# A change to a kernel

A Trainium2 kernel in raw Bass. Each change is traced through the code before it is run; then its result is given, and at the end why.

## The inputs

The reference program's inputs, by name, type and shape:

~~~text
x: float32 [8, 256, 256]
ctx_1024: float32 [8, 256, 256]
fside_Bx1xSxS2_0: float32 [8, 1, 256, 256]
L0_attn_in_proj_w: float32 [256, 1288]
L0_attn_conv_weight: float32 [768, 1, 4]
L0_attn_conv_bias: float32 [768]
L0_attn_dt_bias: float32 [8]
L0_attn_A_log: float32 [8]
L0_attn_D_param: float32 [8]
L0_attn_norm_weight: float32 [512]
L0_attn_out_proj_w: float32 [512, 256]
L0_xattn_Wq: float32 [1024, 256]
L0_xattn_Wk: float32 [1024, 256]
L0_xattn_Wv: float32 [1024, 256]
L0_xattn_Wo: float32 [256, 1024]
L0_ffn_g1: float32 [256]
L0_ffn_g2: float32 [256]
L0_ffn_wq: float32 [256, 256]
L0_ffn_wk: float32 [256, 64]
L0_ffn_wv: float32 [256, 64]
L0_ffn_wo: float32 [256, 256]
L0_ffn_gate: float32 [256, 4]
L0_ffn_w1: float32 [4, 256, 768]
L0_ffn_w2: float32 [4, 768, 256]
L0_ffn_w3: float32 [4, 256, 768]
~~~

## The kernel

This version passes the check below. Parts that the changes do not touch are left out, as marked.

~~~python
from contextlib import ExitStack
import numpy as np
import concourse.bass as bass
from concourse import mybir
F32 = mybir.dt.float32
I32 = mybir.dt.int32
FR = mybir.dt.float32r
ALU = mybir.AluOpType
ACT = mybir.ActivationFunctionType
AX_X = mybir.AxisListType.X
P = 128
B, S, D = 8, 256, 256
# ... lines 13 to 18 left out
DI, NST, NH, HD, TAPS = 512, 128, 8, 64, 4
XT = DI // P
CT = XT + 2
PROJ = 2 * DI + 2 * NST + NH
# ... lines 23 to 27 left out
AH, AKV, AD = 16, 4, 16
# ... lines 29 to 36 left out
C_ID, C_UPTO, C_AFTER, C_CAUSAL, C_ROW, C_LOW = 0, 128, 256, 384, 640, 644
# ... lines 38 to 126 left out
def keep_busy(pe, bank, K, n):
    for _ in range(n):
        pe.matmul(bank[:].rearrange("p (a b) -> p a b", b=P), K["identr"][:],
                  K["identr"][:].unsqueeze(1).to_broadcast([P, GN // P, P]), start=True, stop=True)
def part_high(act, out, psum, scale=None):
    if scale is None:
        return act.activation(out, psum, ACT.Copy)
    return act.activation(out, psum, ACT.Identity, scale=scale)
def part_low(dve, out, psum, high, scale=None):
    return dve.scalar_tensor_tensor(out=out, in0=psum, scalar=1.0 if scale is None else scale,
# ... lines 137 to 144 left out
def load_weights(nc, ctx, I, W, RAWS, K, XN, ps, stored):
# ... lines 146 to 151 left out
    with ExitStack() as own:
        st, mv, rstd, nt = (own.enter_context(nc.sbuf_tensor(f"w_{n}", shape, F32)) for n, shape in
# ... lines 154 to 173 left out
        def _(act):
            act.dma_start(K["const"][:], I["const"][:, 0:C_N]).then_inc(s["const_in"], 16)
            for n in ("rope", "taps", "tapb", "nw", "g1", "g2", "dtb", "alog", "dpar"):
                act.dma_start(K[n][:], I[n]).then_inc(s["small_in"], 16)
            act.wait_ge(s["win_conv_in"], 16)
            act.activation(high[:, :, CONV], raw[:, :, CONV], ACT.Copy).then_inc(s["win_high"], 1)
            act.wait_ge(s["win_gate_in"], 16)
            act.activation(high[:, :, GATE], raw[:, :, GATE], ACT.Copy).then_inc(s["win_high"], 1)
            act.wait_ge(s["const_in"], 16)
            act.activation(K["identr"][:], K["const"][:, C_ID:C_ID + P], ACT.Copy).then_inc(s["identity_rounded"], 1)
            act.wait_ge(s["small_in"], 144)
            act.activation(K["alog"][:], K["alog"][:], ACT.Exp).then_inc(s["alog_exp"], 1)
            for k in range(KD):
                act.wait_ge(s["x_turned"], k + 1)
                part_high(act, K["uh"][:, k, :], ps[k][:]).then_inc(s["x_high"], 1)
        @block.vector
        def _(dve):
            ch = Chain(dve, s["chain"])
            dve.wait_ge(s["x_in"], 16)
            normed(dve, ch, xn, XN, st, mv, rstd, nt, s["x_normed"])
            for i, cols in enumerate((CONV, GATE)):
                dve.wait_ge(s["win_high"], i + 1)
                dve.tensor_tensor(low[:, :, cols], raw[:, :, cols], high[:, :, cols].bitcast(F32),
                                  ALU.subtract).then_inc(s["win_low"], 1)
            for k in range(KD):
                dve.wait_ge(s["x_high"], k + 1)
                part_low(dve, K["ul"][:, k, :], ps[k][:], K["uh"][:, k, :]).then_inc(s["x_low"], 1)
            dve.wait_ge(s["alog_exp"], 1)
            dve.tensor_scalar(K["A"][:], K["alog"][:], -1.0, None, ALU.mult).then_inc(s["constants_ready"], 1)
            dve.tensor_scalar(K["taps"][:], K["taps"][:], 0.5, None, ALU.mult).then_inc(s["constants_ready"], 1)
            dve.tensor_scalar(K["tapb"][:], K["tapb"][:], 0.5, None, ALU.mult).then_inc(s["constants_ready"], 1)
            dve.tensor_scalar(K["nw"][:], K["nw"][:], float(DI) ** 0.5, None, ALU.mult).then_inc(s["constants_ready"], 1)
            ch.sync()
    return s
def project_values(pe, bank, n, context, W):
    t, half = n // 2, n % 2
    for k in range(KD):
        ins = split_matmul(pe, bank[:], [x[:, k, t * P:(t + 1) * P] for x in context],
                           [w[:, k, half * 512:(half + 1) * 512] for w in W["wv"]], k == 0, k == KD - 1)
    return ins
def gate_logits(pe, bank, K, W, ready):
    (hh, hl), gate = K["h"], W["gate"]
    for t in range(GT):
        for k in range(KD):
            ins = split_matmul(pe, bank[:, t * NE:(t + 1) * NE], [x[:, k, t * P:(t + 1) * P] for x in (hh, hl)],
                               [w[:, k, :] for w in gate], k == 0, k == KD - 1)
    ins.then_inc(ready, 1)
def stage_mamba(nc, ctx, g, I, W, RAWS, K, XN, XG, CX, ps, s, w, last):
    with ExitStack() as own:
        def sb(name, shape, dt=F32):
            return own.enter_context(nc.sbuf_tensor(f"a_{name}{g}", shape, dt))
        xs = sb("xs", [P, CT, GN])
        context_high, context_low = K["context"]
        yh, yl = sb("yh", [P, GT, XT, P], FR), sb("yl", [P, GT, XT, P], FR)
        y = sb("y", [P, 2, DI])
        st, nt = sb("st", [P, GT, 6]), sb("nt", [P, 3, GT])
        uh, ul = K["uh"], K["ul"]
        cv, th = sb("cv", [P, 3, GN]), sb("th", [P, 2, GN])
        zg = sb("zg", [P, GT, DI])
        dtf = th[0:NH, 1, :]
        v, r, e, den, zz, z2, acc, dt, a = (sb(n, [P, GT, NH]) for n in "v r e den zz z2 acc dt a".split())
        av = sb("av", [P, 2, NH, P])
        lm = sb("lm", [P, 2, NH, P])
        gm = sb("gm", [P, 2, P])
        g01 = sb("g01", [P, P])
        dec = sb("dec", [P, GT, NH])
        xd = sb("xd", [P, 2, DI])
        xdd = sb("xdd", [P, DI])
        yo, sq = cv[:, 0, :], th[:, 0, :]
        ss, rs, rstd = sb("ss", [P, GT]), sb("rs", [P, GT]), sb("rstd", [P, GT])
        T, J, DB, YO, SM = ps[0:2], ps[2:4], ps[4:6], ps[6], ps[7]
        ZB = (YO, DB[1], T[1], DB[0])
        OUT = (*DB, SM, YO)
        ident = K["const"][:, C_ID:C_ID + P]
# ... lines 248 to 253 stand in the diff
        @block.sync
        def _(sp):
            sp.dma_start(CX[0][:], I["ctxT"][g]).then_inc(s["next_ctx"], 16)
            sp.dma_start(CX[1][:], I["mask"][g]).then_inc(s["next_mask"], 16)
            sp.wait_ge(s["x_times_dt"], 1)
            clear(sp, last)
            sp.wait_ge(s["next_ctx"], 16)
            sp.wait_ge(s["next_mask"], 16)
        @block.gpsimd
        def _(pool):
            ch = Chain(pool, s["rates_chain"])
            if g == 0:
                for k in range(XT):
                    for j in range(P // HD):
                        h, c = k * (P // HD) + j, slice(j * HD, (j + 1) * HD)
                        ins = pool.tensor_scalar(K["dd"][:, k, c], K["const"][:, C_ID + j * HD:C_ID + (j + 1) * HD],
                                                 K["dpar"][:, h:h + 1], None, ALU.mult)
                ins.then_inc(w["diagonal_set"], 1)
            pool.wait_ge(s["den_inverted"], 1)
            ch.link(pool.tensor_tensor(zz[:], e[:], den[:], ALU.mult))
            ch.link(pool.tensor_tensor(z2[:], zz[:], zz[:], ALU.mult))
            ch.link(pool.tensor_scalar(acc[:], z2[:], 1.0 / 15, None, ALU.mult))
            for m in (13, 11, 9, 7, 5, 3):
                ch.link(pool.tensor_scalar(acc[:], acc[:], 1.0 / m, None, ALU.add))
                ch.link(pool.tensor_tensor(acc[:], acc[:], z2[:], ALU.mult))
            ch.link(pool.tensor_scalar(acc[:], acc[:], 1.0, 2.0, ALU.add, ALU.mult))
# ... lines 280 to 285 stand in the diff
        @block.tensor
        def _(pe):
            def dt_projection():
                for k in range(KD):
                    ins = split_matmul(pe, SM[0:NH, :], [w[:, k, PROJ - NH:PROJ] for w in W["win"]],
                                       (uh[:, k, :], ul[:, k, :]), k == 0, k == KD - 1)
                ins.then_inc(s["dt_projected"], 1)
            def turn_dt():
                pe.wait_ge(s["dt_copied"], 1)
                for t in range(GT):
                    ins = pe.transpose(SM[:, t * NH:(t + 1) * NH], dtf[:, t * P:(t + 1) * P], ident[0:NH, 0:NH])
                ins.then_inc(s["dt_turned"], 1)
            dt_projection()
            for n in range(CT):
                if n >= 2:
                    pe.wait_ge(s["conv_done"], n - 1)
                w0 = DI + ORDER[n] * P
                for k in range(KD):
                    ins = split_matmul(pe, J[n % 2][:], [w[:, k, w0:w0 + P] for w in W["win"]],
                                       (uh[:, k, :], ul[:, k, :]), k == 0, k == KD - 1)
                ins.then_inc(s["conv_projected"], 1)
                if n == 0:
                    turn_dt()
                elif n <= GT:
                    t = n - 1
                    for k in range(KD):
                        ins = split_matmul(pe, ZB[t][:], (uh[:, k, t * P:(t + 1) * P], ul[:, k, t * P:(t + 1) * P]),
                                           [w[:, k, 0:DI] for w in W["win"]], k == 0, k == KD - 1)
                    ins.then_inc(s["z_projected"], 1)
            if g:
                gate_logits(pe, T[0], K, W, s["logits_ready"])
            def front(t):
# ... lines 318 to 324 stand in the diff
                if t >= 2:
                    pe.wait_ge(s["x_times_dt"], t - 1)
                for k in range(XT):
                    ins = pe.transpose(T[t % 2][:, k * P:(k + 1) * P], xs[:, k, t * P:(t + 1) * P], ident)
                ins.then_inc(s["x_turned"], 1)
                if t == 0:
                    pe.wait_ge(s["decay_rates"], 1)
                else:
                    pe.wait_ge(s["small_bank_read"], t)
                pe.matmul(SM[:, 0:P], xs[:, XT, t * P:(t + 1) * P], xs[:, XT + 1, t * P:(t + 1) * P], start=True, stop=True)
                if c:
                    pe.matmul(SM[:, P:2 * P], xs[:, XT, (t - 1) * P:t * P], xs[:, XT + 1, t * P:(t + 1) * P],
# ... lines 337 to 343 stand in the diff
                    elif i == 0:
                        pe.wait_ge(s["z_gated"], GT)
                    ins = pe.matmul(bank[:], after, av[:, t % 2, i * HH:(i + 1) * HH, :], start=True, stop=True)
                    ins.then_inc(s["decay_sums_half"], 1)
                pe.wait_ge(s["decay_sums_half"], 2 * t + 2)
                pe.sem_inc(s["decay_sums"], 1)
            def mid(t):
                if t >= 2:
                    pe.wait_ge(s["y_gated"], t - 1)
                if g == 0 and t == 0:
                    pe.wait_ge(w["diagonal_set"], 1)
                for k in range(XT):
                    pe.matmul(J[t % 2][:, k * P:(k + 1) * P], xs[:, k, t * P:(t + 1) * P], K["dd"][:, k, :], start=k == 0, stop=False)
                pe.wait_ge(s["scores_decayed"], t + 1)
                for h in range(NH):
                    ins = pe.matmul(J[t % 2][:, h * HD:(h + 1) * HD], lm[:, t % 2, h, :], xd[:, t % 2, h * HD:(h + 1) * HD],
                                    start=False, stop=h == NH - 1)
                ins.then_inc(s["y_product"], 1)
                if t % QT:
                    pe.wait_ge(s["x_decayed"], t // QT + 1)
                    if t // QT:
                        pe.wait_ge(s["state_part"], t // QT)
                    pe.matmul(YO[:], g01[:], xdd[:], start=True, stop=True).then_inc(s["state_product"], 1)
            def turn(t):
                pe.wait_ge(s["y_gated"], t + 1)
                pe.wait_ge(s["x_times_dt"], min(t + 3, GT))
                if t >= 2:
                    pe.wait_ge(s["y_low"], t - 1)
                for k in range(XT):
                    ins = pe.transpose(T[t % 2][:, k * P:(k + 1) * P], y[:, t % 2, k * P:(k + 1) * P], ident)
                ins.then_inc(s["y_turned"], 1)
            def project(t):
                pe.wait_ge(s["y_low"], t + 1)
                if t == 2:
                    pe.wait_ge(s["small_bank_read"], GT)
                for k in range(XT):
                    ins = split_matmul(pe, OUT[t][:, 0:D], (yh[:, t, k, :], yl[:, t, k, :]),
                                       [w[:, k, :] for w in W["wout"]], k == 0, k == XT - 1)
                ins.then_inc(s["out_projected"], 1)
            for i in range(GT + 1):
                if i < GT:
                    front(i)
                if i >= 1:
                    mid(i - 1)
                if i >= 2:
                    turn(i - 2)
            if g == 0:
                pe.wait_ge(w["mamba_low"], 1)
            project(0)
            turn(GT - 1)
            for t in range(1, GT):
                project(t)
            pe.wait_ge(s["context_low"], 1)
            if g == 0:
                pe.wait_ge(w["mamba_low"], 3)
            for n in range(4):
                ins = project_values(pe, (*T, *J)[n], n, [x[:].rearrange("p (k n) -> p k n", k=KD) for x in K["context"]], W)
            ins.then_inc(s["v_projected"], 1)
            pe.wait_ge(s["v_projected"], 1)
        @block.scalar
# ... lines 404 to 409 stand in the diff
                    act.wait_ge(s["conv_projected"], n + 1)
                    if n >= 3:
                        act.wait_ge(s["conv_silu"], n - 2)
                    act.activation(cv[:, n % 3, :], J[n % 2][:], ACT.Identity, bias=K["tapb"][:, f:f + 1],
                                   scale=K["taps"][:, f, TAPS - 1:TAPS]).then_inc(s["conv_begun"], 1)
                if g and n == CT:
                    act.wait_ge(s["logits_ready"], 1)
                    act.activation(K["logits"][:, (g - 1) * GT:g * GT, :], T[0][:, 0:GT * NE].rearrange("p (t e) -> p t e", e=NE),
                                   ACT.Copy).then_inc(s["logits_copied"], 1)
                if n == 1:
                    act.wait_ge(s["minus_abs_dt"], 1)
                    act.activation(e[:], e[:], ACT.Exp).then_inc(s["exp_dt"], 1)
                if n >= 1:
                    act.wait_ge(s["conv_done"], n)
                    act.activation(xs[:, ORDER[n - 1], :], cv[:, (n - 1) % 3, :], ACT.Silu, scale=2.0).then_inc(s["conv_silu"], 1)
                if 2 <= n < GT + 2:
                    t = n - 2
                    act.wait_ge(s["z_projected"], t + 1)
                    act.activation(zg[:, t, :], ZB[t][:], ACT.Silu).then_inc(s["z_gated"], 1)
            def high(t):
                act.wait_ge(s["y_turned"], t + 1)
                part_high(act, yh[:, t].rearrange("p k n -> p (k n)"), T[t % 2][:]).then_inc(s["y_high"], 1)
            def squares(t):
                act.wait_ge(s["y_gated"], t + 1)
# ... lines 434 to 453 stand in the diff
                for j, bank in enumerate(DB):
                    act.wait_ge(s["decay_sums_half"], 2 * t + j + 1)
                    act.activation(lm[:, t % 2, j * HH:(j + 1) * HH, :], bank[:], ACT.Exp).then_inc(s["decays_exp"], 1)
                act.wait_ge(s["small_bank_read"], t + 1)
                act.activation(dec[:, t, :], dec[:, t, :], ACT.Exp).then_inc(s["chunk_decays_exp"], 1)
                if t + 2 < GT:
                    masks(t + 2)
                for i in range(2 * t, min(2 * t + 2, len(SPLIT))):
                    split_high(i)
                if t >= 2:
                    squares(t - 2)
                    high(t - 2)
            squares(GT - 2)
            high(GT - 2)
            act.wait_ge(s["next_ctx"], 16)
            act.wait_ge(s["y_product"], GT)
            act.activation(context_high[:], CX[0][:].rearrange("p k n -> p (k n)"), ACT.Copy).then_inc(s["context_high"], 1)
            squares(GT - 1)
            high(GT - 1)
        @block.vector
        def _(dve):
            ch = Chain(dve, s["chain"])
            def convolve(n):
                f = ORDER[n]
                dve.wait_ge(s["conv_begun"], n + 1)
                out = cv[:, n % 3, :].rearrange("p (b l) -> p b l", b=2)
                src = J[n % 2][:].rearrange("p (b l) -> p b l", b=2)
                for k in range(1, TAPS):
                    if k > 1:
                        ch.sync()
                    ins = dve.scalar_tensor_tensor(out=out[:, :, k:], in0=src[:, :, 0:S - k],
                                                   scalar=K["taps"][:, f, TAPS - 1 - k:TAPS - k], in1=out[:, :, k:],
                                                   op0=ALU.mult, op1=ALU.add)
                    if k < TAPS - 1:
                        ch.then(ins)
                ins.then_inc(s["conv_done"], 1)
            def split_low(i):
                n, k = SPLIT[i]
                dve.wait_ge(w["mamba_high"], i + 1)
                dve.tensor_tensor(piece_of(W[n][1], n, k, SIZE[n]), piece_of(RAWS[n], n, k, SIZE[n]),
                                  piece_of(W[n][0], n, k, SIZE[n]).bitcast(F32), ALU.subtract).then_inc(w["mamba_low"], 1)
            convolve(0)
            dve.wait_ge(s["dt_turned"], 1)
            ch.link(dve.tensor_tensor(v[:], SM[:, 0:GT * NH].rearrange("p (t h) -> p t h", t=GT),
                                      K["dtb"][:].unsqueeze(1).to_broadcast([P, GT, NH]), ALU.add))
            ch.link(dve.tensor_scalar(r[:], v[:], 0.0, None, ALU.max))
            dve.scalar_tensor_tensor(out=e[:], in0=r[:], scalar=-2.0, in1=v[:], op0=ALU.mult,
                                     op1=ALU.add).then_inc(s["minus_abs_dt"], 1)
            convolve(1)
            dve.wait_ge(s["exp_dt"], 1)
            ch.link(dve.tensor_scalar(den[:], e[:], 2.0, None, ALU.add))
            dve.reciprocal(den[:], den[:]).then_inc(s["den_inverted"], 1)
            for n in range(2, CT):
                convolve(n)
            def heads(ap):
                return ap.rearrange("p (h d) -> p h d", h=NH)
            def wide(ap):
                return ap.unsqueeze(2).to_broadcast([P, NH, HD])
            def front(t):
                c = t % QT
                dve.wait_ge(s["chunk_scores"], t + 1)
                ch.link(dve.tensor_tensor(gm[:, t % 2, :], SM[:, 0:P], upto, ALU.mult))
                if c:
                    if t // QT:
                        dve.wait_ge(s["state_product"], t // QT)
                    ch.link(dve.tensor_copy(g01[:], SM[:, P:2 * P]))
                dve.tensor_copy(dec[:, t, :], SM[:, 2 * P:2 * P + NH]).then_inc(s["small_bank_read"], 1)
                if t >= 2:
                    dve.wait_ge(s["y_product"], t - 1)
                dve.tensor_tensor(heads(xd[:, t % 2, :]), heads(T[t % 2][:]), wide(dt[:, t, :]), ALU.mult).then_inc(s["x_times_dt"], 1)
            def decays(t):
                dve.wait_ge(s["decays_exp"], 2 * t + 2)
                dve.tensor_tensor(lm[:, t % 2], lm[:, t % 2], gm[:, t % 2, :].unsqueeze(1).to_broadcast([P, NH, P]),
                                  ALU.mult).then_inc(s["scores_decayed"], 1)
                if t % QT:
                    dve.wait_ge(s["chunk_decays_exp"], t)
                    dve.wait_ge(s["x_times_dt"], t)
# ... lines 531 to 553 left out
            for i in range(GT + 1):
                if i < GT:
                    if i == 0:
# ... lines 557 to 562 left out
                        dve.wait_ge(s["decay_rates"], 1)
# ... lines 564 to 587 left out
def stage_cross(nc, ctx, g, W, RAWS, K, XN, XG, CX, KL, ps, s, w, last):
    with ExitStack() as own:
# ... lines 590 to 665 left out
        def _(pe):
            def project_v(n):
                bank = (PJ, *S3)[n % 4]
                pe.wait_ge(s["v_placed_by_scalar"], n - 3)
                project_values(pe, bank, n, c, W).then_inc(s["v_projected"], 1)
# ... lines 671 to 787 left out
        def _(act):
            def place_v(n):
                t, half, bank = n // 2, n % 2, (PJ, *S3)[n % 4]
                if n >= 4:
                    act.wait_ge(s["v_projected"], n - 3)
                act.activation(va[:, t, half * 8:half * 8 + 8, 0:XD], bank[:].rearrange("p (h d) -> p h d", h=8),
                               ACT.Copy).then_inc(s["v_placed_by_scalar"], 1)
            def place(j, which):
                act.wait_ge(s["qk_projected"], projected(j, which))
                if which == 0:
                    if j >= 2:
                        act.wait_ge(s["scores_ready"], 4 * (j - 1))
                    for hp, r in enumerate(own_rows):
                        ins = act.activation(qst[r, j % 2, hp, :], bank_of(j, which)[r, :], ACT.Copy)
                    ins.then_inc(s["q_high"], 1)
                else:
# ... lines 804 to 806 left out
                    act.activation(kh[:], bank_of(j, which)[:], ACT.Copy).then_inc(s["k_high"], 1)
            def high(i):
# ... lines 809 to 811 left out
                act.activation(heads(0, i % GT), TB[i][:].rearrange("p (k n) -> p k n", k=4), ACT.Copy).then_inc(s["heads_high"], 1)
# ... lines 813 to 825 left out
            for n in range(NHD):
                for qt in range(QT):
                    act.wait_ge(s["scores_masked"], 2 * n + qt + 1)
                    act.activation(pp[:, n % 3, qt, :], pp[:, n % 3, qt, :], ACT.Exp, bias=nm[:, n % 4, qt:qt + 1],
                                   scale=-1.0).then_inc(s["probs_exp"], 1)
                if n % 2:
# ... lines 832 to 834 left out
                    act.activation(pt[:, 0, :], T2[0][:], ACT.Copy).then_inc(s["probs_placed_by_scalar"], 1)
                if next_projection(n - 1):
                    place(*next_projection(n - 1))
                if n % 4 == 3 and n // 4 < len(SPLIT):
# ... lines 839 to 841 left out
                    act.activation(piece_of(W[name][0], name, k, SIZE[name]), piece_of(RAWS[name], name, k, SIZE[name]),
                                   ACT.Copy).then_inc(w["cross_high"], 1)
# ... lines 844 to 848 left out
        def _(dve):
            ch = Chain(dve, s["chain"])
            def place_v(n):
                t, half, bank = n // 2, n % 2, (PJ, *S3)[n % 4]
                dve.wait_ge(s["v_projected"], n - 3)
                dve.tensor_copy(va[:, t, half * 8:half * 8 + 8, 0:XD],
                                bank[:].rearrange("p (h d) -> p h d", h=8)).then_inc(s["v_placed_by_vector"], 1)
            def masked(n):
# ... lines 857 to 860 left out
                for qt in range(QT):
                    dve.tensor_tensor_reduce(out=pp[:, n % 3, qt, :], in0=S3[n % 3][:, qt * S:(qt + 1) * S],
                                             in1=mask[:, b * QT + qt, :], scale=-1.0, scalar=3e38, op0=ALU.add,
# ... lines 864 to 929 left out
def stage_attention(nc, ctx, g, I, W, K, XN, XG, RAW, rows_of, ps, s, weights_in, last):
    weights, at_rows, at_out = rows_of
    with ExitStack() as own:
# ... lines 933 to 943 left out
        rstd, scale = roots[:, 0], roots[:, 1]
# ... lines 945 to 1028 left out
        def _(pe):
            keep_busy(pe, OB[1], K, 16)
            transposes_in(pe, xr, ident, TB, KD, s["y_normed"], s["y_turned"])
            keep_busy(pe, OB[1], K, 10)
# ... lines 1033 to 1120 left out
            keep_busy(pe, OB[1], K, 8)
# ... lines 1122 to 1124 left out
            keep_busy(pe, BB, K, 6)
# ... lines 1126 to 1164 left out
            for hf in range(2):
                if hf:
                    keep_busy(pe, OB[1], K, 12)
                pe.wait_ge(s["h_normed"], QT * (hf + 1))
                turn_half(hf, xr, TB[1 - hf], s["h_turned"])
            if g < NG - 1:
                keep_busy(pe, OB[1], K, 10)
        @block.scalar
        def _(act):
# ... lines 1174 to 1176 left out
            def split(t):
# ... lines 1178 to 1180 left out
                act.activation(ks[:, t, :, 0, :], k, ACT.Copy).then_inc(s["qk_high"], 1)
                act.activation(qs[:, t, :, 0, :], q, ACT.Copy).then_inc(s["qk_high"], 1)
            def copy_k(hf):
                act.wait_ge(s["k_turned"], hf + 1)
                act.activation(kT[:, cols(hf)], KB[hf][:, 0:QT * P], ACT.Copy).then_inc(s["k_copied"], 1)
            def mask_first(hf, r):
                act.wait_ge(s["first_q_built"], hf + 1)
                act.activation(qv[:, 0, r, cols(hf)], QB[hf][:, 0:QT * P], ACT.Copy, scale=rows(r)).then_inc(s["first_masked"], 1)
            def place_first_q(hf):
                act.wait_ge(s["first_q_built"], hf + 1)
                act.activation(first_q(hf), QB[hf][:, 0:QT * P], ACT.Copy).then_inc(s["first_q_placed"], 1)
            def place_first_kv(hf):
                act.wait_ge(s["first_kv_built"], hf + 1)
                act.activation(kv[:, 0, :, cols(hf)], VB[hf][:].rearrange("p (c n) -> p c n", c=2),
                               ACT.Copy).then_inc(s["first_kv_placed"], 1)
            def built(i):
                m, what = i // 3 + 1, i % 3
                act.wait_ge(s["built_ready"], i + 1)
                if what == 0:
                    act.wait_ge(s["q_masked"], 2 * (REP - FIRST) + REP * (m - 1))
                    ins = act.activation(qb, BB[:], ACT.Copy)
                else:
                    if m >= 2:
                        act.wait_ge(s["scores_ready"], PER * (m - 1))
                    ins = act.activation(kv[:, m % 2, what - 1, :], BB[:], ACT.Copy)
# ... lines 1206 to 1220 left out
            for n in range(NHD + 1):
                if n < NHD:
                    act.wait_ge(s["scores_masked"], 2 * n + 1)
                    act.activation(pp[:, n % 4, 0:P], pp[:, n % 4, 0:P], ACT.Exp, bias=nm[:, n % 4, 0:1],
                                   scale=-1.0).then_inc(s["probs_exp"], 1)
                    act.wait_ge(s["scores_masked"], 2 * n + 2)
                    act.activation(pp[:, n % 4, P:NB * P], pp[:, n % 4, P:NB * P], ACT.Exp, bias=nm[:, n % 4, 1:2],
                                   scale=-1.0).then_inc(s["probs_exp"], 1)
                if n >= 1 and n % 2:
# ... lines 1230 to 1233 left out
                    act.activation(pt[:, place % 4, :], TB[place % 2][:, 0:NB * P], ACT.Copy).then_inc(s["probs_placed_by_scalar"], 1)
# ... lines 1235 to 1259 left out
        def _(dve):
# ... lines 1261 to 1266 left out
            for t in range(GT):
                dve.tensor_scalar(xr[:, t, :], XG[:, t, :], mv[:, t, 0:1], scale[:, t:t + 1],
# ... lines 1269 to 1293 left out
            def masked(n):
# ... lines 1295 to 1297 left out
                for qt in range(QT):
                    w = slice(qt * P, qt * P + (qt + 1) * P)
                    dve.tensor_tensor_reduce(out=pp[:, n % 4, w], in0=SB[n % 3][:, w], in1=causal[:, (QT - 1 - qt) * P:QT * P],
                                             scale=-AD ** -0.5, scalar=3e38, op0=ALU.add, op1=ALU.min,
# ... lines 1302 to 1384 left out
def stage_experts(nc, ctx, I, K, W, RAW, normed_rows, out, at_stage, ps, s, stored):
    with ExitStack() as own:
# ... lines 1387 to 1405 left out
        ids, which = sb("ids", [P, SW], I32), sb("which", [P, SW], I32)
# ... lines 1407 to 1417 left out
        upto, after = K["const"][:, C_UPTO:C_UPTO + P], K["const"][:, C_AFTER:C_AFTER + P]
# ... lines 1419 to 1469 left out
        def _(pe):
# ... lines 1471 to 1473 left out
            pe.matmul(SUMS[:, 0:NT * NE], upto, chosen, start=True, stop=True)
            pe.matmul(SUMS[:, NT * NE:2 * NT * NE], upto, chosen, start=True, stop=False)
# ... lines 1476 to 1546 left out
        def _(act):
            act.wait_ge(s["logits_ready"], 1)
            act.activation(lg[:, NT - GT:NT, :], LG[:, 0:GT * NE].rearrange("p (t e) -> p t e", e=NE),
                           ACT.Copy).then_inc(s["logits_copied"], 1)
# ... lines 1551 to 1554 left out
            for i in range(len(PIECES)):
                act.activation(piece(wh, i), piece(RAW, i), ACT.Copy).then_inc(s["weights_high"], 1)
                if i == 5:
                    act.wait_ge(s["chosen"], 2)
                    act.activation(ch_[:], comb[:], ACT.Copy).then_inc(s["weights_rounded"], 1)
# ... lines 1560 to 1564 left out
            for n in range(SLOTS + 1):
                if n < SLOTS:
                    act.wait_ge(s["up_first"], n + 1)
                    act.activation(th[:, n % 2, 0:MID], UA[:], ACT.Tanh, scale=0.5).then_inc(s["first_tanh"], 1)
                if n:
# ... lines 1570 to 1572 left out
                    act.activation(hh[:, (n - 1) % 2, 0:4].rearrange("p a b -> p (a b)"), HT0[:], ACT.Copy).then_inc(s["hidden_high"], 1)
                    act.wait_ge(s["hidden_turned"], 2 * n)
                    act.activation(hh[:, (n - 1) % 2, 4:HT].rearrange("p a b -> p (a b)"), HT1[:, 0:END],
                                   ACT.Copy).then_inc(s["hidden_high"], 1)
                if n < SLOTS:
                    act.wait_ge(s["up_last"], n + 1)
                    act.activation(th[:, n % 2, MID:HID], UB[:, 0:END], ACT.Tanh, scale=0.5).then_inc(s["last_tanh"], 1)
# ... lines 1580 to 1582 left out
        def _(dve):
# ... lines 1584 to 1634 left out
                ch.link(dve.tensor_tensor(begin[:, e + 1:e + 2], begin[:, e:e + 1], tiles[:, e:e + 1], ALU.add))
            ch.then(dve.tensor_tensor(tmp[:], slotf[:], tiles[:].unsqueeze(1).to_broadcast([P, NT, NE]), ALU.is_lt))
            ch.link(dve.tensor_tensor(slotf[:], slotf[:], begin[:, 0:NE].unsqueeze(1).to_broadcast([P, NT, NE]), ALU.add))
            ch.link(dve.tensor_tensor(slotf[:], slotf[:], tmp[:], ALU.mult))
            shape = [P, NT, SW]
            numbers = iota[:, 1:SW + 1]
            dve.wait_ge(s["weights_rounded"], 1)
            ch.link(dve.tensor_tensor(cl_[:], comb[:], ch_[:].bitcast(F32), ALU.subtract))
            for e in range(NE):
                if e >= 2:
                    dve.wait_ge(s["lists_ready"], e - 1)
                ch.then(dve.tensor_tensor(in_slot[:], numbers.unsqueeze(1).to_broadcast(shape),
                                          slotf[:, :, e].unsqueeze(2).to_broadcast(shape), ALU.is_equal))
                ch.link(dve.tensor_tensor(in_row[:, e % 2], iota.unsqueeze(1).to_broadcast([P, NT, P]),
                                          rowf[:, :, e].unsqueeze(2).to_broadcast([P, NT, P]), ALU.is_equal))
                for i, v in enumerate((tok, ch_[:, :, e].bitcast(F32), cl_[:, :, e].bitcast(F32))):
                    ch.then(dve.tensor_tensor(marks[:, e % 2, :, i * SW:(i + 1) * SW], in_slot[:],
                                              v.unsqueeze(2).to_broadcast(shape), ALU.mult))
                ch.sync()
                dve.sem_inc(s["positions_ready"], 1)
            ch.link(dve.tensor_scalar(whichf[:], numbers, begin[:, 1:2], None, ALU.is_ge))
            for e in range(2, NE):
                ch.link(dve.scalar_tensor_tensor(out=whichf[:], in0=numbers, scalar=begin[:, e:e + 1], in1=whichf[:],
                                                 op0=ALU.is_ge, op1=ALU.add))
            ch.then(dve.tensor_copy(which[:], whichf[:]))
            ch.then(dve.tensor_scalar(past[:], numbers, begin[:, NE:NE + 1], tok[:, 0:1], ALU.is_ge, ALU.mult))
            dve.wait_ge(s["lists_ready"], NE)
            ch.link(dve.tensor_copy(ws[:], LIST[:, SW:2 * SW]))
            ch.then(dve.tensor_tensor(ws[:], ws[:], LIST[:, 2 * SW:3 * SW], ALU.add))
            ch.link(dve.tensor_tensor(idf[:], past[:], LIST[:, 0:SW], ALU.add))
            ch.link(dve.tensor_copy(ids[:], idf[:]))
            dve.sem_inc(s["slots_ready"], 1)
            def x_low(n):
                dve.wait_ge(s["x_high"], KD * (n + 1))
                for k in range(KD):
                    part_low(dve, xl[:, n % 2, k], XB[:, k * P:(k + 1) * P], xh[:, n % 2, k],
                             K["g2"][:, k:k + 1]).then_inc(s["x_low"], 1)
            def silu(n, bank, cols, tanh, done):
                dve.wait_ge(tanh, n + 1)
                dve.scalar_tensor_tensor(out=th[:, n % 2, cols], in0=th[:, n % 2, cols], scalar=1.0, in1=bank,
                                         op0=ALU.add, op1=ALU.mult).then_inc(done, 1)
            def gated(n, bank, cols, silu_, done):
                dve.wait_ge(silu_, n + 1)
                dve.tensor_tensor(p3[:, n % 2, cols], th[:, n % 2, cols], bank, ALU.mult).then_inc(done, 1)
            def hidden_low(n):
                for i, (bank, m) in enumerate(((HT0[:], slice(0, 4)), (HT1[:, 0:END], slice(4, HT)))):
                    dve.wait_ge(s["hidden_high"], 2 * n + i + 1)
                    part_low(dve, hl[:, n % 2, m].rearrange("p a b -> p (a b)"), bank,
                             hh[:, n % 2, m].rearrange("p a b -> p (a b)")).then_inc(s["hidden_low"], 1)
            def scale_rows(n):
                dve.wait_ge(s["down_ready"], n + 1)
                if n >= 2:
                    dve.wait_ge(s["scattered"], 16 * (n - 1))
                dve.tensor_scalar(ys[:, n % 2, :], DN[n % 2][:, 0:D], ws[:, n:n + 1], None, ALU.mult).then_inc(s["rows_scaled"], 1)
            low_piece(0)
            low_piece(1)
            x_low(0)
            low_piece(2)
            low_piece(3)
            for n in range(SLOTS + 1):
                if n < SLOTS:
                    silu(n, UA[:], slice(0, MID), s["first_tanh"], s["first_silu"])
                if n:
                    hidden_low(n - 1)
                if n < SLOTS:
                    silu(n, UB[:, 0:END], slice(MID, HID), s["last_tanh"], s["last_silu"])
                    gated(n, UB[:, END:MID], slice(MID, HID), s["last_silu"], s["last_ready"])
                if n + 1 < SLOTS:
                    x_low(n + 1)
                if n < SLOTS:
                    dve.wait_ge(s["up_mid"], n + 1)
                    gated(n, UC[:], slice(0, MID), s["first_silu"], s["first_ready"])
                if n:
                    scale_rows(n - 1)
# ... lines 1709 to 1715 stand in the diff
         "exp_dt y_high y_squares chunk_decays_exp logits_ready logits_copied den_inverted rates_chain chain")
SEM_B = ("probs_placed_by_scalar probs_placed_by_vector q_moved_even q_moved_odd k_moved_even k_moved_odd "
         "k_low_moved_even k_low_moved_odd q_low k_high ones_set v_placed_by_scalar v_placed_by_vector v_projected k_low qk_projected "
         "scores_masked scores_ready probs_exp probs_turned heads_normalised values_ready heads_low "
         "heads_turned x_turned x_low out_projected q_high heads_high "
         "x_high chain residual_added")
SEM_C = ("first_q_built first_q_placed first_kv_built first_kv_placed first_masked v_copied next_x_in residual_added stored h_low ones_set repeat_set qk_high qk_low built_placed scores_ready "
         "q_masked y_normed y_turned y_low qkv_projected built_ready scores_masked "
         "probs_exp probs_placed_by_scalar probs_placed_by_vector probs_turned heads_normalised values_ready "
         "k_turned k_copied next_normed next_low next_turned heads_turned heads_low out_projected h_normed "
         "h_turned y_high qk_rotated next_high heads_high h_ready h_squares h_high chain layer_norm_ready")
SEM_E = ("tables_in logits_ready logits_copied logits_shifted gate_exp chain chosen counted weights_rounded "
         "positions_ready lists_ready slots_ready weights_high weights_low_by_pool weights_low_by_vector "
         "gathered_0 gathered_1 gathered_2 x_turned x_high x_low up_first up_last up_mid first_tanh last_tanh "
         "first_silu last_silu last_ready first_ready hidden_turned hidden_high hidden_low down_ready rows_scaled scattered")
def decoder_layer(nc, I, out):
    with ExitStack() as ctx:
        def sb(name, shape, dt=F32):
            return ctx.enter_context(nc.sbuf_tensor(name, shape, dt))
        ps = [ctx.enter_context(nc.psum_tensor(f"bank{i}", [P, 512], F32)) for i in range(8)]
        K = {"const": sb("const", [P, C_N]), "g2": sb("g2", [P, KD]), "logits": sb("logits", [P, NT, NE])}
        gate_high = sb("gate_high", [P, KD, NE], FR)
        at_gate_low = nc.sbuf_base
        gate = gate_high, sb("gate_low", [P, KD, NE], FR)
        normed_rows = nc.dram_tensor("normed_rows", (TOK, D), F32, kind="Internal").ap()
        at_rows, at_out = (t.rearrange("(g t p) d -> g p t d", t=GT, p=P) for t in (normed_rows, out))
        sC = semaphores(nc, ctx, "c", SEM_C)
        weights_in = ctx.enter_context(nc.semaphore("e_weights_in"))
        with ExitStack() as attn:
            sA = semaphores(nc, attn, "a", SEM_A)
            sB = semaphores(nc, attn, "b", SEM_B)
            def sb(name, shape, dt=F32):
                return attn.enter_context(nc.sbuf_tensor(name, shape, dt))
            at_weights = nc.sbuf_base
            W = {"gate": gate}
            RAWS = {"gate": nc.alloc_sbuf_tensor_at("raw_gate", [P, KD, NE], F32, offset=at_gate_low)}
            for n, shape in (("win", [P, KD, PROJ]), ("wout", [P, XT, D]), ("wq", [P, KD, XI]), ("wk", [P, KD, XI]),
                             ("wv", [P, KD, XI]), ("wo", [P, ET, D]), ("aqkv", [P, KD, AQKV]), ("awo", [P, KD, D])):
                if n == "aqkv":
                    assert nc.sbuf_base - at_weights >= 4 * NE * (KD * UP + HT * D)
                high = sb(n + "_high", shape, FR)
                RAWS[n] = nc.alloc_sbuf_tensor_at("raw_" + n, shape, F32, offset=nc.sbuf_base)
                W[n] = (high, sb(n + "_low", shape, FR))
            RAW = (nc.alloc_sbuf_tensor_at("raw_up", [P, NE, KD, UP], F32, offset=at_weights),
                   nc.alloc_sbuf_tensor_at("raw_down", [P, NE, HT, D], F32, offset=at_weights + 4 * NE * KD * UP))
            K["rope"], K["taps"], K["tapb"], K["nw"] = sb("rope", [P, QT, 3, AD // 2]), sb("taps", [P, CT, TAPS]), sb("tapb", [P, CT]), sb("nw", [P, XT])
            K["moments"], K["dd"] = sb("moments", [P, GT, 2]), sb("dd", [P, XT, P])
            K["uh"], K["ul"] = sb("uh", [P, KD, GN], FR), sb("ul", [P, KD, GN], FR)
            K["identr"] = sb("identr", [P, P], FR)
            K["g1"] = sb("g1", [P, KD])
            K["dtb"], K["alog"], K["A"], K["dpar"] = sb("dtb", [P, NH]), sb("alog", [P, NH]), sb("A", [P, NH]), sb("dpar", [P, NH])
            at_x = nc.sbuf_base
            XN, XG = sb("XN", [P, GT, D]), sb("XG", [P, GT, D])
            at_context = nc.sbuf_base
            CX = sb("context", [P, KD, GN]), sb("mask", [P, GT, S])
            assert at_x % 32 == at_context % 32 == 0
            KL = [nc.alloc_sbuf_tensor_at(f"k_low_twice{i}", [P, 2, GN], FR, offset=at)
                  for i, at in enumerate((at_context, at_x))]
            at_stage = nc.sbuf_base
            K["context"] = [nc.alloc_sbuf_tensor_at(f"context_{n}", [P, KD * GN], FR, offset=at_stage + i * 4 * KD * GN)
                            for i, n in enumerate(("high", "low"))]
            w = load_weights(nc, ctx, I, W, RAWS, K, XN, ps, sC["stored"])
            for g in range(NG):
                stage_mamba(nc, ctx, g, I, W, RAWS, K, XN, XG, CX, ps, sA, w, sC)
                stage_cross(nc, ctx, g, W, RAWS, K, XN, XG, CX, KL, ps, sB, w, sA)
                stage_attention(nc, ctx, g, I, W, K, XN, XG, RAW, (I, at_rows, at_out), ps, sC, weights_in, sB)
        assert nc.sbuf_base == at_weights
        sE = {"weights_in": weights_in, **semaphores(nc, ctx, "e", SEM_E)}
        stage_experts(nc, ctx, I, K, W, RAW, normed_rows, out, at_stage, ps, sE, sC["stored"])
def kernel(x, ctx_1024, fside_Bx1xSxS2_0, L0_attn_in_proj_w, L0_attn_conv_weight, L0_attn_conv_bias, L0_attn_dt_bias,
           L0_attn_A_log, L0_attn_D_param, L0_attn_norm_weight, L0_attn_out_proj_w, L0_xattn_Wq, L0_xattn_Wk,
           L0_xattn_Wv, L0_xattn_Wo, L0_ffn_g1, L0_ffn_g2, L0_ffn_wq, L0_ffn_wk, L0_ffn_wv, L0_ffn_wo, L0_ffn_gate,
           L0_ffn_w1, L0_ffn_w2, L0_ffn_w3):
# ... lines 1789 to 1816 left out
    I = {n: nc.dram_tensor(f"in_{n}", a.shape, F32, kind="ExternalInput").ap()
                           for n, a in ((n, arrays[f"in_{n}"]) for n in laid)}
# ... lines 1819 to 1822 left out
~~~

## The check

Each version is built for the chip and then run in the instruction-level simulator with its race detector on. The run must end, and the outputs must be finite and agree with the reference within bounds. A version can fail by a data race, a semaphore race, a deadlock, NaN or inf, wrong values, a read of memory that it has not written, or a refusal by the build. The simulator fills memory that was never written with NaN and refuses most reads of bytes that still belong to an earlier tile.

## Change 1, to the kernel above

~~~diff
--- before.py
+++ after.py
@@ -248,6 +248,7 @@
         upto, after = K["const"][:, C_UPTO:C_UPTO + P], K["const"][:, C_AFTER:C_AFTER + P]
         ORDER = [XT, XT + 1, *range(XT)]
         HH = NH // 2
+        EARLY_MASKS = 2
         SIZE = {n: W[n][0].shape[1] * W[n][0].shape[2] for n in LATE}
         SPLIT = pieces(IN_MAMBA, SIZE) if g == 0 else []
         block = own.enter_context(nc.Block())
@@ -280,6 +281,13 @@
             ch.link(pool.tensor_tensor(acc[:], acc[:], zz[:], ALU.mult))
             ch.link(pool.tensor_tensor(dt[:], acc[:], r[:], ALU.add))
             pool.tensor_tensor(a[:], dt[:], K["A"][:].unsqueeze(1).to_broadcast([P, GT, NH]), ALU.mult).then_inc(s["decay_rates"], 1)
+            pool.wait_ge(s["decay_rates"], 1)
+            for t in range(EARLY_MASKS):
+                if t >= 2:
+                    pool.wait_ge(s["decay_sums"], t - 1)
+                for h in range(NH):
+                    ins = pool.tensor_scalar(av[:, t % 2, h, :], upto, a[:, t, h:h + 1], None, ALU.mult)
+                ins.then_inc(s["early_masked"], 1)
             pool.wait_ge(s["context_high"], 1)
             pool.tensor_tensor(context_low[:], CX[0][:].rearrange("p k n -> p (k n)"), context_high[:].bitcast(F32),
                                ALU.subtract).then_inc(s["context_low"], 1)
@@ -318,7 +326,7 @@
                 c = t % QT
                 if t == 0:
                     pe.wait_ge(s["conv_done"], CT)
-                    keep_busy(pe, SM, K, 9)
+                    keep_busy(pe, SM, K, 3)
                     pe.wait_ge(s["conv_silu"], CT)
                     if g:
                         pe.wait_ge(s["logits_copied"], 1)
@@ -337,7 +345,10 @@
                               start=True, stop=True)
                 ins = pe.matmul(SM[:, 2 * P:2 * P + NH], upto if c else after, a[:, t, :], start=True, stop=True)
                 ins.then_inc(s["chunk_scores"], 1)
-                pe.wait_ge(s["decays_masked"], t + 1)
+                if t < EARLY_MASKS:
+                    pe.wait_ge(s["early_masked"], t + 1)
+                else:
+                    pe.wait_ge(s["decays_masked"], t + 1 - EARLY_MASKS)
                 for i, bank in enumerate(DB):
                     if t:
                         pe.wait_ge(s["decays_exp"], 2 * t - 1 + i)
@@ -404,6 +415,13 @@
         def _(act):
             act.wait_ge(s["dt_projected"], 1)
             act.activation(dtf, SM[0:NH, :], ACT.Copy).then_inc(s["dt_copied"], 1)
+            def masks(t):
+                act.wait_ge(s["decay_rates"], 1)
+                if t >= 2:
+                    act.wait_ge(s["decay_sums"], t - 1)
+                for h in range(NH):
+                    ins = act.activation(av[:, t % 2, h, :], upto, ACT.Copy, scale=a[:, t, h:h + 1])
+                ins.then_inc(s["decays_masked"], 1)
             for n in range(CT + 1):
                 if n < CT:
                     f = ORDER[n]
@@ -434,20 +452,11 @@
                 if t:
                     act.wait_ge(s["y_squares"], t)
                 act.activation(sq, y[:, t % 2, :], ACT.Square, accum_out=ss[:, t:t + 1]).then_inc(s["y_squares"], 1)
-            def masks(t):
-                act.wait_ge(s["decay_rates"], 1)
-                if t >= 2:
-                    act.wait_ge(s["decay_sums"], t - 1)
-                for h in range(NH):
-                    ins = act.activation(av[:, t % 2, h, :], upto, ACT.Copy, scale=a[:, t, h:h + 1])
-                ins.then_inc(s["decays_masked"], 1)
             def split_high(i):
                 n, k = SPLIT[i]
                 act.wait_ge(*((w["wout_scaled"], 1) if n == "wout" else (w[f"{n}_in"], 16)))
                 act.activation(piece_of(W[n][0], n, k, SIZE[n]), piece_of(RAWS[n], n, k, SIZE[n]),
                                ACT.Copy).then_inc(w["mamba_high"], 1)
-            masks(0)
-            masks(1)
             for t in range(GT):
                 if t >= 2:
                     act.wait_ge(s["y_product"], t - 1)
@@ -1709,7 +1718,7 @@
                 if n + FIRST_LOWS < len(BY_VECTOR):
                     low_piece(n + FIRST_LOWS)
             ch.sync()
-SEM_A = ("context_high context_low v_projected next_ctx next_mask x_times_dt decay_rates decay_sums decays_masked dt_projected dt_copied dt_turned "
+SEM_A = ("early_masked context_high context_low v_projected next_ctx next_mask x_times_dt decay_rates decay_sums decays_masked dt_projected dt_copied dt_turned "
          "conv_done conv_projected z_projected conv_silu x_turned small_bank_read chunk_scores "
          "decays_exp z_gated decay_sums_half scores_decayed y_product x_decayed state_part "
          "state_product y_gated y_low y_turned residual_added out_projected conv_begun minus_abs_dt "
~~~

### Trace

1. The diff, hunk by hunk:
 - `EARLY_MASKS = 2`, a Python constant in `stage_mamba`.
 - Pool: a wait on `decay_rates`, then masks for t = 0 and 1 into `av[:, t % 2]`, reading `upto` and `a`, with increments of the new `early_masked`.
 - PE `front(0)`: `keep_busy(pe, SM, K, 9)` becomes 3; bank SM.
 - PE `front(t)`: the wait before the decay matmuls becomes `early_masked` for t < 2, else `decays_masked` at t - 1.
 - ACT: `masks` is defined earlier, and the calls `masks(0)`, `masks(1)` are removed.
 - `SEM_A` gains `early_masked`.

2. Are the added Pool instructions legal? `pool.tensor_scalar(av[:, t % 2, h, :], upto, a[:, t, h:h + 1], None, ALU.mult)` has output [128, 128] in SBUF, input [128, 128] in SBUF (`K["const"]`) and a [P, 1] fp32 scalar in SBUF. No operand is PSUM, so the Pool restriction is not touched. The g == 0 `K["dd"]` product has the same operand kinds on the same engine. The value is fp32 `upto * a`, which is what ACT's Copy with `scale=a[...]` gave; a mask multiplied by one rate leaves nothing to round differently.

3. Does Pool read `a` before it has landed? `a` is written by the instruction just before, with `.then_inc(s["decay_rates"], 1)`. The Trainium skill's GPSIMD reference warns that consecutive Pool instructions are no barrier between the Q7 cores. The added `pool.wait_ge(s["decay_rates"], 1)` stands directly between that write and the first mask. The only printed increment of `decay_rates` is that one, so value 1 means all of `a`, for every t and h. `upto` is loaded in `load_weights`, where ACT waits for `const_in` at 16, and Pool already reads `K["const"]` in group 0. Closed.

4. Does one increment cover eight masks? For t = 0, h = 0..7 write eight disjoint 128-column strips of slot 0, and only h = 7 carries `early_masked`. An instruction completes when all eight cores have finished their share with writes drained, and each core takes the instructions in order on its own 16 partitions. So value 1 means slot 0 is complete, and value 2, after t = 1, slot 1. No mask reads another's output, so nothing is needed between them. With `EARLY_MASKS` = 2 the `if t >= 2` branch is never taken.

5. Counts on the PE side, with GT = 4 (GN = 512, P = 128):
 - t = 0: `early_masked` >= 1; t = 1: >= 2. Pool ends at 2.
 - t = 2: `decays_masked` >= 3 - 2 = 1; t = 3: >= 2.
 ACT now calls only `masks(t + 2)` for t = 0 and 1, that is masks(2) and masks(3), so `decays_masked` takes 1 and 2. Each wait is met by exactly the right slot's write. Any other wait on `decays_masked` would starve above 2; none is printed outside `front`. Parts of the DVE block are left out, so this rests on the printed waits.

6. Slot reuse across engines: slot 0 is now written by Pool (t = 0) and then by ACT (t = 2). Is write after write ordered, and write after read? masks(2) waits for `decay_sums` >= 1. PE increments that through `pe.sem_inc` after `pe.wait_ge(s["decay_sums_half"], 2)`, and both halves read `av[:, 0]` after `early_masked` >= 1. The path is Pool write, early_masked, two matmuls complete, decay_sums, ACT write. For slot 1: masks(3) waits for `decay_sums` >= 2, which needs `decay_sums_half` >= 4, after `early_masked` >= 2. Closed both ways. ACT's read of `a` keeps its own `decay_rates` wait inside `masks`.

7. What did PE learn from the old ACT wait? `masks(0)` came after ACT's whole `n` loop, so old `decays_masked` >= 1 also proved that every z read and conv read by ACT was over. Pool's increment does not prove all of that. The PE writes after it need their own cover:
 - DB[0], DB[1] (also ZB[3], ZB[1]): `pe.wait_ge(s["z_gated"], GT)` at t = 0, i = 0, before either bank is written.
 - T[1] (ZB[2]) in `front(1)` and YO (ZB[0]) in `mid(1)`: later on PE than that same wait.
 - T[0]: not in ZB; for g > 0 the logits copy is covered by `logits_copied`.
 - J[0], J[1] in `mid`: ACT's read increments `conv_begun`, DVE waits for it before `conv_done`, and PE waited `conv_done` at CT = 6.
 - SM: ACT's `dtf` read is behind `dt_copied`, which PE waits for in `turn_dt`; DVE's read of the transposed dt precedes its last `conv_done` increment.
 - `xs` as operand: `conv_silu` >= CT. `a` as operand: `decay_rates` >= 1.
 None leaned on the removed ordering.

8. What did ACT itself lose? With masks(0) and masks(1) gone, its first chunk iteration goes from the n loop to `decay_sums_half` >= 1, then Exp into `lm[:, 0]`. That wait is on the bank read, and `lm` has no earlier writer in this group. `dec[:, 0]` is behind `small_bank_read` >= 1. `split_high` waits on `wout_scaled` for `wout` and on its own load semaphores for the others. Closed.

9. Could a cycle appear? Pool needs `den_inverted` (DVE, after convolve(1)), then runs its chain and both masks with no further foreign wait. PE `front(0)` needs Pool and `z_gated` = 4, which ACT gives in its n loop without any mask. ACT t = 0 needs `decay_sums_half` 1 and 2, then `decay_sums` 1 for masks(2); PE gives these in `front(0)` with no wait on ACT's masks. ACT t = 1 needs `front(1)`: `decays_exp` >= 1 and 2, done at ACT's t = 0. PE `front(2)` needs `decays_masked` 1 and `decays_exp` 3 and 4, from ACT t = 0 and t = 1; ACT t = 1 also calls masks(3), needing `decay_sums` 2 from `front(1)`. No cycle. Pool's later `context_high` wait is after the masks, and its producer ACT waits on nothing Pool does after them.

10. `keep_busy` at 3: each call's matmuls start and stop in SM and their values are never read. The chunk matmuls that follow use `start=True` and overwrite SM[:, 0:P], [P:2P] when c, and the 8 columns at 2P. With c = 0, DVE does not read [P:2P]. Fewer fillers change only time.

11. The new semaphore: A has 44 names, B 32, C 48, plus `weights_in`, 125 together; the load's names are not printed in full. Reset for group 1: the A dictionary goes to `stage_cross` as `last`, as for `decays_masked`. `early_masked` is in that dictionary, and its last increment is awaited by PE in `front(1)`. The body of `clear` is left out; a name in `SEM_A` is what the diff supplies. Were it not reset, the others could not be either.

12. Weighing: no fault is met. The riskiest new access is ACT's write of `av[:, 0]` for t = 2 over Pool's, closed by `act.wait_ge(s["decay_sums"], t - 1)` behind PE's `early_masked` wait; next is PE's DB write with ACT's progress no longer implied, closed by the `z_gated` wait. What remains is the unprinted DVE lines. The forecast is a pass.

Verdict before the run: it passes the check (chance of passing: 91 in 100).

### Result

The version passed the check. It also gave the right result on a Trainium2 chip.

## Why change 1 passed

A near version failed with a semaphore race:

~~~text
SemaphoreRace: PE (I-417) waits for semaphore $157 a_decays_masked >= 2, which can be met by Pool (I-310) (incremented it to 2) and also by Activation (I-677) (incremented it to 3): on hardware the wait may pass after either.
~~~

From that version to this one:

~~~diff
--- before.py
+++ after.py
@@ -288,5 +288,5 @@
                 for h in range(NH):
                     ins = pool.tensor_scalar(av[:, t % 2, h, :], upto, a[:, t, h:h + 1], None, ALU.mult)
-                ins.then_inc(s["decays_masked"], 1)
+                ins.then_inc(s["early_masked"], 1)
             pool.wait_ge(s["context_high"], 1)
             pool.tensor_tensor(context_low[:], CX[0][:].rearrange("p k n -> p (k n)"), context_high[:].bitcast(F32),
@@ -346,5 +346,8 @@
                 ins = pe.matmul(SM[:, 2 * P:2 * P + NH], upto if c else after, a[:, t, :], start=True, stop=True)
                 ins.then_inc(s["chunk_scores"], 1)
-                pe.wait_ge(s["decays_masked"], t + 1)
+                if t < EARLY_MASKS:
+                    pe.wait_ge(s["early_masked"], t + 1)
+                else:
+                    pe.wait_ge(s["decays_masked"], t + 1 - EARLY_MASKS)
                 for i, bank in enumerate(DB):
                     if t:
@@ -1716,5 +1719,5 @@
                     low_piece(n + FIRST_LOWS)
             ch.sync()
-SEM_A = ("context_high context_low v_projected next_ctx next_mask x_times_dt decay_rates decay_sums decays_masked dt_projected dt_copied dt_turned "
+SEM_A = ("early_masked context_high context_low v_projected next_ctx next_mask x_times_dt decay_rates decay_sums decays_masked dt_projected dt_copied dt_turned "
          "conv_done conv_projected z_projected conv_silu x_turned small_bank_read chunk_scores "
          "decays_exp z_gated decay_sums_half scores_decayed y_product x_decayed state_part "
~~~

The likeliest break was one counter fed by two engines. In the near version Pool's masks for t = 0 and 1 and ACT's for t = 2 and 3 all incremented `decays_masked`, and PE waited `pe.wait_ge(s["decays_masked"], t + 1)`. ACT's masks(2) waits only for `decay_rates` and `decay_sums` >= 1. PE gives that after `front(0)`, which needs Pool's first increment and not its second. Nothing therefore orders Pool's t = 1 increment before ACT's first. The count can reach 2 through ACT while `av[:, 1]` is unfinished. The message names this: the wait for 2 can be met by Pool (to 2) and also by Activation (to 3 in that run).

Here Pool's masks increment only `early_masked` (1, 2), awaited as `pe.wait_ge(s["early_masked"], t + 1)` for t < 2. ACT alone increments `decays_masked` (1, 2), awaited as `t + 1 - EARLY_MASKS` for t = 2 and 3. Each awaited value has one producer engine. The rule comes from the message: on hardware such a wait may pass after either increment. Pool's own read of `a` is ordered by `pool.wait_ge(s["decay_rates"], 1)`. The Trainium skill's GPSIMD reference asks for such a wait where a core reads partitions that another core wrote; here `a` and the masks cover the same 128 partitions, so each core reads only its own, and no run shown tests the kernel without the wait. The chip result shows this version right; the near version on a chip is not run.

The trace in hindsight. The forecast was right. Step 5 decided it: PE's two waits per semaphore match Pool's increments 1 and 2 and ACT's 1 and 2. It does not say why a shared counter would fail, and step 12 ranks the reuse of `av[:, 0]` as riskiest instead, though the near version failed at the wait. The recount agrees: 44 + 32 + 48 + 1 = 125 semaphores, CT = 6, GT = 4. Step 11 rests on the left-out body of `clear`, and its "the others could not be either" is a guess. Step 5 rests partly on unprinted DVE lines. The pass settles both doubts for the simulator, and the right chip result is consistent with them.

To carry over. When part of a loop's work moves to another engine, check whether both engines increment the semaphore that a third waits on; unless, for each wait, every increment that it does not count is ordered after the wait or after the increments that it counts, give each producer its own semaphore and recount the waits.
